# A change to a kernel

A Trainium2 kernel in Tile for eight cores. Each change is traced through the code before it is run; then its result is given, and at the end why.

## The reference

~~~python
import numpy as np
import jax
import jax.numpy as jnp
def _softmax(x, axis=-1):
    return jax.nn.softmax(x, axis=axis)
def _gelu(x):
    return jax.nn.gelu(x, approximate=True)
def _silu(x):
    return jax.nn.silu(x)
def _sigmoid(x):
    return jax.nn.sigmoid(x)
def _layernorm(x, axis=-1, eps=1e-05):
    m = jnp.mean(x, axis=axis, keepdims=True)
    v = jnp.var(x, axis=axis, keepdims=True)
    return (x - m) / jnp.sqrt(v + eps)
def _scatter_add(tgt, idx, src, axis=0):
    return tgt.at[idx].add(src)
def _segment_sum(src, seg, n):
    return jax.ops.segment_sum(src, seg, n)
kernel_name = 'mk_seq_preln_d1_jaxref_r8_34f60e'
def setup_float32(seed: int=0):
    np.random.seed(seed)
    _w = jnp.asarray
    def _L0_attn_setup():
        import jax, jax.numpy as jnp
        import numpy as np
        EPS = 1e-05
        NUM_HEADS = 16
        FEATURE_DIM = 16
        CHUNK = 64
        def _phi(x):
            f = x.shape[-1]
            return (x[..., :, None] * x[..., None, :]).reshape(*x.shape[:-1], f * f)
        key = jax.random.key(0)
        ks = jax.random.split(key, 5)
        b, l, d = (4, 256, 128)
        h, f = (NUM_HEADS, FEATURE_DIM)
        hd = d // h
        scale = 0.02
        return {'hidden_states': jax.random.normal(ks[0], (b, l, d), jnp.float32), 'Wq': jax.random.normal(ks[1], (d, h * f), jnp.float32) * scale, 'Wk': jax.random.normal(ks[2], (d, h * f), jnp.float32) * scale, 'Wv': jax.random.normal(ks[3], (d, h * hd), jnp.float32) * scale, 'Wo': jax.random.normal(ks[4], (h * hd, d), jnp.float32) * scale}
    _L0_attn_in = _L0_attn_setup()
    def _L0_ffn_setup():
        import jax, jax.numpy as jnp
        import numpy as np
        B, S, D, E, K = (4, 256, 128, 8, 2)
        H = 4 * D
        key = jax.random.key(0)
        ks = jax.random.split(key, 4)
        sc = lambda n: 1.0 / np.sqrt(n)
        return {'x': jax.random.normal(ks[0], (B, S, D), jnp.float32), 'gate_w': jax.random.normal(ks[1], (D, E), jnp.float32) * sc(D), 'gate_b': jnp.zeros((E,), jnp.float32), 'w1': jax.random.normal(ks[2], (E, D, H), jnp.float32) * sc(D), 'b1': jnp.zeros((E, H), jnp.float32), 'w2': jax.random.normal(ks[3], (E, H, D), jnp.float32) * sc(H), 'b2': jnp.zeros((E, D), jnp.float32)}
    _L0_ffn_in = _L0_ffn_setup()
    _d = {'L0_attn_hidden_states': _L0_attn_in['hidden_states'], 'L0_attn_Wq': _L0_attn_in['Wq'], 'L0_attn_Wk': _L0_attn_in['Wk'], 'L0_attn_Wv': _L0_attn_in['Wv'], 'L0_attn_Wo': _L0_attn_in['Wo'], 'L0_ffn_gate_w': _L0_ffn_in['gate_w'], 'L0_ffn_gate_b': _L0_ffn_in['gate_b'], 'L0_ffn_w1': _L0_ffn_in['w1'], 'L0_ffn_b1': _L0_ffn_in['b1'], 'L0_ffn_w2': _L0_ffn_in['w2'], 'L0_ffn_b2': _L0_ffn_in['b2']}
    _x0 = _d['L0_attn_hidden_states']
    _d['L0_attn_hidden_states'] = jax.random.normal(jax.random.fold_in(jax.random.key(0), 1), (16, 256, 128), dtype=_x0.dtype)
    del _x0
    return _d
def reference_float32(L0_attn_hidden_states, L0_attn_Wq, L0_attn_Wk, L0_attn_Wv, L0_attn_Wo, L0_ffn_gate_w, L0_ffn_gate_b, L0_ffn_w1, L0_ffn_b1, L0_ffn_w2, L0_ffn_b2):
    def _L0_attn_ref(hidden_states, Wq, Wk, Wv, Wo):
        import jax, jax.numpy as jnp
        import numpy as np
        EPS = 1e-05
        NUM_HEADS = 16
        FEATURE_DIM = 16
        CHUNK = 64
        def _phi(x):
            f = x.shape[-1]
            return (x[..., :, None] * x[..., None, :]).reshape(*x.shape[:-1], f * f)
        b, l, d = hidden_states.shape
        h, f = (NUM_HEADS, FEATURE_DIM)
        hd = d // h
        q = (hidden_states @ Wq).reshape(b, l, h, f).transpose(0, 2, 1, 3)
        k = (hidden_states @ Wk).reshape(b, l, h, f).transpose(0, 2, 1, 3)
        v = (hidden_states @ Wv).reshape(b, l, h, hd).transpose(0, 2, 1, 3)
        q = q * f ** (-0.5)
        n = l // CHUNK
        qc = q.reshape(b, h, n, CHUNK, f)
        kc = k.reshape(b, h, n, CHUNK, f)
        vc = v.reshape(b, h, n, CHUNK, hd)
        phi_q = _phi(qc)
        phi_k = _phi(kc)
        mask = jnp.tril(jnp.ones((CHUNK, CHUNK), dtype=q.dtype))
        def step(carry, inp):
            S, z = carry
            pq, pk, qi, ki, vi = inp
            inter_o = jnp.einsum('bhcf,bhfd->bhcd', pq, S)
            inter_z = jnp.einsum('bhcf,bhf->bhc', pq, z)
            A = jnp.einsum('bhcf,bhsf->bhcs', qi, ki) ** 2 * mask
            intra_o = jnp.einsum('bhcs,bhsd->bhcd', A, vi)
            intra_z = A.sum(-1)
            o = (inter_o + intra_o) / (inter_z + intra_z + EPS)[..., None]
            S = S + jnp.einsum('bhcf,bhcd->bhfd', pk, vi)
            z = z + pk.sum(2)
            return ((S, z), o)
        f2 = f * f
        S0 = jnp.zeros((b, h, f2, hd), q.dtype)
        z0 = jnp.zeros((b, h, f2), q.dtype)
        xs = (jnp.moveaxis(phi_q, 2, 0), jnp.moveaxis(phi_k, 2, 0), jnp.moveaxis(qc, 2, 0), jnp.moveaxis(kc, 2, 0), jnp.moveaxis(vc, 2, 0))
        _, o = jax.lax.scan(step, (S0, z0), xs)
        o = jnp.moveaxis(o, 0, 2).reshape(b, h, l, hd)
        o = o.transpose(0, 2, 1, 3).reshape(b, l, h * hd)
        return o @ Wo
    def _L0_ffn_ref(x, gate_w, gate_b, w1, b1, w2, b2):
        import jax, jax.numpy as jnp
        import numpy as np
        B, S, D, E, K = (4, 256, 128, 8, 2)
        H = 4 * D
        Bx, Sx, Dx = x.shape
        n_exp = w1.shape[0]
        logits = jnp.einsum('bsd,de->bse', x, gate_w) + gate_b
        scores = jax.nn.softmax(logits, axis=-1)
        topk_s, topk_i = jax.lax.top_k(scores, K)
        onehot = jax.nn.one_hot(topk_i, n_exp, dtype=scores.dtype)
        dispatch = jnp.einsum('bske,bsk->bse', onehot, topk_s)
        xf = x.reshape(-1, Dx)
        wf = dispatch.reshape(-1, n_exp)
        out = jnp.zeros_like(xf)
        for i in range(n_exp):
            wi = wf[:, i:i + 1]
            h = jax.nn.relu(xf * wi @ w1[i] + b1[i])
            y = h @ w2[i] + b2[i]
            out = jnp.where(wi > 0, y, out)
        return out.reshape(Bx, Sx, Dx)
    x = L0_attn_hidden_states
    x = x + _L0_attn_ref(_layernorm(x, axis=-1), L0_attn_Wq, L0_attn_Wk, L0_attn_Wv, L0_attn_Wo)
    x = x + _L0_ffn_ref(_layernorm(x, axis=-1), L0_ffn_gate_w, L0_ffn_gate_b, L0_ffn_w1, L0_ffn_b1, L0_ffn_w2, L0_ffn_b2)
    return x
_drawn_inputs = setup_float32
def setup_float32(seed=0):
    import zlib
    import numpy as np
    out = dict(_drawn_inputs(seed))
    spreads = {'L0_ffn_gate_b': (0.0, 0.1), 'L0_ffn_b1': (0.0, 0.1), 'L0_ffn_b2': (0.0, 0.1)}
    factors = {}
    for name, (base, spread) in spreads.items():
        noise = np.random.default_rng([zlib.crc32(name.encode()), seed]).standard_normal(out[name].shape)
        drawn = base * np.exp(spread * noise) if base else spread * noise
        out[name] = jnp.asarray(drawn.astype(out[name].dtype))
    for name, factor in factors.items():
        out[name] = (out[name] * factor).astype(out[name].dtype)
    return out
def setup_inputs():
    return {k: jnp.asarray(v).astype(jnp.bfloat16) for k, v in setup_float32(0).items()}
def reference(**inputs):
    out = reference_float32(**{k: v.astype(jnp.float32) for k, v in inputs.items()})
    return jax.tree.map(lambda v: v.astype(jnp.bfloat16), out)
~~~

## The kernel

This version passes the check below. Lines that stand in the diff are not repeated here, as marked.

~~~python
import concourse.bass as bass
import concourse.tile as tile
from concourse import mybir
# ... lines 4 to 12 stand in the diff
    nc = tc.nc
    x = ins["L0_attn_hidden_states"]
    Wq, Wk, Wv, Wo = (ins["L0_attn_" + n] for n in ("Wq", "Wk", "Wv", "Wo"))
    gw, gb = ins["L0_ffn_gate_w"], ins["L0_ffn_gate_b"]
    w1, b1, w2, b2 = (ins["L0_ffn_" + n] for n in ("w1", "b1", "w2", "b2"))
    out = outs[0]
# ... lines 19 to 60 stand in the diff
            sl = mask[64 * hh : 64 * hh + 64, :]
# ... lines 62 to 110 stand in the diff
            for j in range(2):
                nc.vector.bn_stats(out=st[:, j, :], in_=src[:, j, :])
                nc.vector.bn_aggr(out=mv[:, j, :], in_=st[:, j, :])
            lg = wp.tile([128, 2], F32, name=name + "lg")
            rs = wp.tile([128, 2], F32, name=name + "rs")
# ... lines 116 to 126 stand in the diff
                nc.vector.tensor_scalar(
# ... lines 128 to 154 stand in the diff
                    nc.tensor.matmul(
# ... lines 156 to 162 stand in the diff
                    dst, lhsT=kbd[r, T, i].rearrange("r par t -> r (par t)"), rhs=qT[r, T, 64 * i : 256],
                    start=True, stop=True, tile_position=(32 * s, 0),
                )
            def square(dst, src, on_act):
                if on_act:
                    nc.scalar.activation(out=dst, in_=src, func=ACTF.Square)
# ... lines 169 to 190 stand in the diff
                    s = 2 * u + s2
                    for T in range(2):
                        score(T, s, 2, sc[:, s2, 192 * T + 64 : 192 * T + 192])
                        score(T, s, 3, sc[:, s2, 192 * T : 192 * T + 64])
# ... lines 195 to 203 stand in the diff
                for tt, lhs, i in (
                    (0, a1[:, 256:384], 0), (0, a1[:, 0:128], 1), (1, a1[:, 384:512], 0), (1, a1[:, 128:256], 1),
                    (1, a2[:, 128:256], 2), (1, a2[:, 0:128], 3),
                ):
                    nc.tensor.matmul(
# ... lines 209 to 214 stand in the diff
            )
            rec = wp.tile([128, 2, 16], F32, name="rec")
            nc.vector.reciprocal(out=rec[:], in_=den[:])
            o = wp.tile([128, 2, 16, 8], BF, name="o")
            for tt in range(2):
                nc.vector.tensor_tensor(
                    out=o[:, tt].rearrange("p (a c) e -> p a c e", c=2),
                    in0=pav[:, tt, :, 0:16].rearrange("p a (c e) -> p a c e", c=2),
# ... lines 223 to 340 stand in the diff
~~~

## The check

Each version is built for the chip and then run in the instruction-level simulator with its race detector on. The run must end, and the outputs must be finite and agree with the reference within bounds. A version can fail by a data race, a semaphore race, a deadlock, NaN or inf, wrong values, a read of memory that it has not written, or a refusal by the build. The simulator fills memory that was never written with NaN and refuses most reads of bytes that still belong to an earlier tile. Tile gives a tile its slot at its first write; tiles of one tag take their slots in the order in which the code first writes them, while other ready work may be reordered; a deadlock over slots is found when the kernel is built.

## Change 1, to the kernel above

~~~diff
--- before.py
+++ after.py
@@ -4,9 +4,12 @@
 BF = mybir.dt.bfloat16
 F32 = mybir.dt.float32
 U16 = mybir.dt.uint16
+F16 = mybir.dt.float16
+I32 = mybir.dt.int32
 ALU = mybir.AluOpType
 ACTF = mybir.ActivationFunctionType
 AX = mybir.AxisListType
+NS = 258
 def input_shard_spec():
     return {"L0_attn_hidden_states": (("core_a", "core_b", "hbm"), None, None)}
 def kernel(tc, ins, outs):
@@ -19,42 +22,48 @@
     with (
         tc.sbuf_pool(name="const", bufs=1) as cp,
         tc.sbuf_pool(name="work", bufs=2) as wp,
-        tc.sbuf_pool(name="hid", bufs=3) as hp,
-        tc.psum_pool(name="pg", bufs=4) as pg,
+        tc.psum_pool(name="pg", bufs=3) as pg,
+        tc.psum_pool(name="pa", bufs=1) as pa,
         tc.psum_pool(name="ps", bufs=2) as ps,
     ):
         nc.scalar.preload_act_table_set("natural_log_exp_and_others")
         x_sb = [cp.tile([128, 2, 128], BF, name=f"x{b}") for b in range(2)]
-        for b in range(2):
-            nc.sync.dma_start(out=x_sb[b][:], in_=x[b].rearrange("(p j) d -> p j d", j=2))
         wq_sb = cp.tile([128, 256], BF, name="wq")
         wk_sb = cp.tile([128, 256], BF, name="wk")
         wv_sb = cp.tile([128, 128], BF, name="wv")
         wo_sb = cp.tile([128, 136], BF, name="wo")
         gw_sb = cp.tile([128, 8], BF, name="gw")
         gb_sb = cp.tile([128, 8], BF, name="gb")
-        b1_sb = cp.tile([8, 512], BF, name="b1")
-        b2_sb = cp.tile([8, 128], BF, name="b2")
+        wr_sb = cp.tile([128, 8, 512], BF, name="wr")
+        b2_sb = cp.tile([128, 128], BF, name="b2")
         w1_sb = cp.tile([128, 8, 512], BF, name="w1")
         w2_sb = cp.tile([128, 8, 4, 128], BF, name="w2")
+        for b in range(2):
+            nc.sync.dma_start(out=x_sb[b][:], in_=x[b].rearrange("(p j) d -> p j d", j=2))
+        nc.scalar.dma_start(out=wq_sb[:], in_=Wq[:, :])
         nc.scalar.dma_start(out=wk_sb[:], in_=Wk[:, :])
-        nc.scalar.dma_start(out=wq_sb[:], in_=Wq[:, :])
         nc.sync.dma_start(out=wv_sb[:], in_=Wv[:, :])
+        nc.sync.dma_start(out=gw_sb[:], in_=gw[:, :])
         nc.sync.dma_start(out=wo_sb[:, 0:128], in_=Wo[:, :])
-        nc.sync.dma_start(out=gw_sb[:], in_=gw[:, :])
         nc.sync.dma_start(out=gb_sb[:], in_=gb[:].unsqueeze(0).to_broadcast([128, 8]))
-        nc.sync.dma_start(out=b1_sb[:], in_=b1[:, :])
-        nc.sync.dma_start(out=b2_sb[:], in_=b2[:, :])
-        for q in range(2):
-            nc.sync.dma_start(out=w1_sb[:, 4 * q : 4 * q + 4, :], in_=w1[4 * q : 4 * q + 4].rearrange("e d h -> d e h"))
-            nc.sync.dma_start(
-                out=w2_sb[:, 4 * q : 4 * q + 4], in_=w2[4 * q : 4 * q + 4].rearrange("e (p h) d -> p e h d", h=4)
-            )
         ident = cp.tile([128, 128], BF, name="ident")
         nc.gpsimd.memset(ident[:], 0.0)
         nc.gpsimd.affine_select(
             out=ident[:], in_=ident[:], compare_op=ALU.not_equal, fill=1.0, base=0, pattern=[[-1, 128]], channel_multiplier=1
         )
+        eps_t = cp.tile([128, 1], F32, name="eps")
+        nc.gpsimd.memset(eps_t[:], 1e-5)
+        par_t = cp.tile([128, 2], F32, name="par")
+        nc.vector.tensor_reduce(
+            out=par_t[:], in_=ident[:].rearrange("p (g a f) -> p a g f", a=2, f=16), axis=AX.XY, op=ALU.add
+        )
+        nc.vector.tensor_scalar(out=par_t[:], in0=par_t[:], scalar1=0.25, scalar2=None, op0=ALU.mult)
+        vbd = cp.tile([128, 2, 4, 8, 18], BF, name="vbd")
+        nc.gpsimd.memset(vbd[:], 0.0)
+        nc.gpsimd.memset(vbd[0:64, :, :, :, 16], 1.0)
+        nc.gpsimd.memset(vbd[64:128, :, :, :, 17], 1.0)
+        A1 = [cp.tile([128, 8, 512], BF, name=f"A1_{b}") for b in range(2)]
+        A2 = [cp.tile([128, 8, 256], BF, name=f"A2_{b}") for b in range(2)]
         mask = cp.tile([128, 64], BF, name="mask")
         nc.gpsimd.memset(mask[:], 1.0)
         for hh in range(2):
@@ -62,49 +71,57 @@
             nc.gpsimd.affine_select(
                 out=sl, in_=sl, compare_op=ALU.is_ge, fill=0.0, base=0, pattern=[[1, 64]], channel_multiplier=-1
             )
-        neghalf = cp.tile([128, 2], F32, name="neghalf")
-        nc.gpsimd.memset(neghalf[:], -0.5)
-        ones = cp.tile([128, 128], BF, name="ones")
-        nc.gpsimd.memset(ones[:], 1.0)
-        iota = cp.tile([128, 8], F32, name="iota")
-        nc.gpsimd.iota(iota[:], pattern=[[1, 8]], base=0, channel_multiplier=0, allow_small_or_imprecise_dtypes=True)
-        eps_t = cp.tile([128, 1], F32, name="eps")
-        nc.gpsimd.memset(eps_t[:], 1e-5)
-        A1 = [cp.tile([128, 8, 512], BF, name=f"A1_{b}") for b in range(2)]
-        A2 = [cp.tile([128, 8, 256], BF, name=f"A2_{b}") for b in range(2)]
-        vbd = cp.tile([128, 2, 4, 8, 18], BF, name="vbd")
         for b in range(2):
             nc.gpsimd.memset(A1[b][:, :, 0:64], 0.0)
             nc.gpsimd.memset(A2[b][:, :, 0:64], 0.0)
-        nc.gpsimd.memset(vbd[:], 0.0)
-        nc.gpsimd.memset(vbd[0:64, :, :, :, 16], 1.0)
-        nc.gpsimd.memset(vbd[64:128, :, :, :, 17], 1.0)
-        wkm = cp.tile([128, 2, 256], BF, name="wkm")
-        nc.gpsimd.memset(wkm[:], 0.0)
-        wk_v = wk_sb[:].rearrange("d (g par f) -> d g par f", par=2, f=16)
-        for par in range(2):
-            dst = wkm[:, par, :].rearrange("d (g par f) -> d g par f", par=2, f=16)
-            nc.vector.tensor_scalar(
-                out=dst[:, :, par, :], in0=wk_v[:, :, par, :], scalar1=0.25, scalar2=None, op0=ALU.mult
-            )
-        b1T = cp.tile([128, 4, 8], F32, name="b1T")
-        b1v = b1_sb[:].rearrange("e (p h) -> e p h", h=4)
-        tb = pg.tile([128, 4, 8], BF, name="g")
-        for h in range(4):
-            nc.tensor.transpose(tb[:, h, :], b1v[:, :, h], ident[0:8, 0:8])
-        nc.vector.tensor_copy(out=b1T[:], in_=tb[:])
-        tw = pg.tile([128, 128], BF, name="g")
-        nc.tensor.transpose(tw[:], wo_sb[:, 0:128], ident[:])
+        ones = cp.tile([128, 128], BF, name="ones")
+        nones = cp.tile([128, 128], BF, name="nones")
+        ntri = cp.tile([128, 128], BF, name="ntri")
+        iota = cp.tile([128, 8], F32, name="iota")
+        iotas = cp.tile([128, NS], F16, name="iotas")
+        oh = cp.tile([128, 2, 2, 128], BF, name="oh")
+        gc = cp.tile([128, 8], F32, name="gc")
+        gch = cp.tile([128, 8], BF, name="gch")
+        gcl = cp.tile([128, 8], BF, name="gcl")
+        gbf = cp.tile([128, 8], F32, name="gbf")
         woT = cp.tile([128, 128], BF, name="woT")
-        nc.vector.tensor_copy(out=woT[:], in_=tw[:])
-        tg = pg.tile([128, 16], F32, name="g")
-        nc.tensor.matmul(tg[:, 0:8], lhsT=woT[:], rhs=gw_sb[:], start=True, stop=True)
-        nc.tensor.matmul(tg[:, 8:16], lhsT=ones[:], rhs=gw_sb[:], start=True, stop=True)
-        nc.vector.tensor_copy(out=wo_sb[:, 128:136], in_=tg[:, 0:8])
-        gsum = cp.tile([128, 8], F32, name="gsum")
-        nc.vector.tensor_copy(out=gsum[:], in_=tg[:, 8:16])
-        gbf = cp.tile([128, 8], F32, name="gbf")
-        nc.vector.tensor_copy(out=gbf[:], in_=gb_sb[:])
+        def late_consts():
+            nc.gpsimd.memset(b2_sb[:], 0.0)
+            nc.sync.dma_start(out=w1_sb[127:128], in_=b1[:, :].unsqueeze(0))
+            nc.sync.dma_start(out=b2_sb[0:8, :], in_=b2[:, :])
+            for q in range(2):
+                es = slice(4 * q, 4 * q + 4)
+                nc.sync.dma_start(out=w1_sb[0:127, es, :], in_=w1[es, 0:127].rearrange("e d h -> d e h"))
+                nc.sync.dma_start(out=wr_sb[0:127, es, :], in_=w1[es, 127, :].unsqueeze(0).to_broadcast([127, 4, 512]))
+                nc.sync.dma_start(out=w2_sb[:, es], in_=w2[es].rearrange("e (p h) d -> p e h d", h=4))
+            nc.gpsimd.memset(ones[:], 1.0)
+            nc.gpsimd.memset(nones[:], -1.0)
+            nc.gpsimd.affine_select(
+                out=ntri[:], in_=nones[:], compare_op=ALU.is_ge, fill=0.0, base=0, pattern=[[-1, 128]], channel_multiplier=1
+            )
+            nc.gpsimd.iota(iota[:], pattern=[[1, 8]], base=0, channel_multiplier=0, allow_small_or_imprecise_dtypes=True)
+            nc.gpsimd.iota(iotas[:], pattern=[[1, NS]], base=-1, channel_multiplier=0, allow_small_or_imprecise_dtypes=True)
+            nc.gpsimd.memset(oh[:], 0.0)
+            for q in range(4):
+                es = slice(2 * q, 2 * q + 2)
+                nc.gpsimd.tensor_tensor(
+                    out=w1_sb[0:127, es, :], in0=w1_sb[0:127, es, :], in1=wr_sb[0:127, es, :], op=ALU.subtract
+                )
+        def gate_consts():
+            tg = pg.tile([128, 8], F32, name="g")
+            nc.tensor.matmul(tg[:], lhsT=ones[:], rhs=gw_sb[:], start=True, stop=True)
+            nc.vector.scalar_tensor_tensor(
+                out=gc[:], in0=tg[:], scalar=-1.0 / 128, in1=gw_sb[:], op0=ALU.mult, op1=ALU.add
+            )
+            nc.vector.tensor_copy(out=gch[:], in_=gc[:])
+            nc.vector.tensor_tensor(out=gcl[:], in0=gc[:], in1=gch[:], op=ALU.subtract)
+            tw = pg.tile([128, 128], BF, name="g")
+            nc.tensor.transpose(tw[:], wo_sb[:, 0:128], ident[:])
+            nc.vector.tensor_copy(out=woT[:], in_=tw[:])
+            tg2 = pg.tile([128, 8], F32, name="g")
+            nc.tensor.matmul(tg2[:], lhsT=woT[:], rhs=gch[:], start=True, stop=True)
+            nc.vector.tensor_copy(out=wo_sb[:, 128:136], in_=tg2[:])
+            nc.gpsimd.tensor_copy(out=gbf[:], in_=gb_sb[:])
         def stats(src, name):
             st = wp.tile([128, 2, 6], F32, name=name + "st")
             mv = wp.tile([128, 2, 2], F32, name=name + "mv")
@@ -116,11 +133,10 @@
             nc.scalar.activation(out=lg[:], in_=mv[:, :, 1], func=ACTF.Ln, bias=eps_t[:], scale=1.0)
             nc.scalar.activation(out=rs[:], in_=lg[:], func=ACTF.Exp, bias=0.0, scale=-0.5)
             return mv, rs
-        xsT = cp.tile([128, 2, 2, 128], BF, name="xsT")
-        msk = cp.tile([128, 2, 2, 8], U16, name="msk")
-        oh = cp.tile([128, 2, 2, 8], BF, name="oh")
         x2 = cp.tile([128, 2, 2, 128], F32, name="x2")
-        for b in range(2):
+        S = [{}, {}]
+        def stage_qkv(b):
+            st = S[b]
             mv, rs = stats(x_sb[b], "l1")
             xn = wp.tile([128, 2, 128], BF, name="xn")
             for j in range(2):
@@ -128,27 +144,31 @@
                     out=xn[:, j, :], in0=x_sb[b][:, j, :], scalar1=mv[:, j, 0:1], scalar2=rs[:, j : j + 1],
                     op0=ALU.subtract, op1=ALU.mult,
                 )
+            yield
             tp = pg.tile([128, 4, 128], BF, name="g")
             for j in range(2):
                 nc.tensor.transpose(tp[:, j, :], xn[:, j, :], ident[:])
+            for j in range(2):
                 nc.tensor.transpose(tp[:, 2 + j, :], x_sb[b][:, j, :], ident[:])
             xnT = wp.tile([128, 256], BF, name="xnT")
             nc.vector.tensor_copy(out=xnT[:].rearrange("d (p j) -> d j p", j=2), in_=tp[:, 0:2, :])
-            xrT = wp.tile([128, 2, 128], BF, name="xrT")
+            xrT = st["xrT"] = wp.tile([128, 2, 128], BF, name="xrT")
             nc.scalar.copy(out=xrT[:], in_=tp[:, 2:4, :])
-            qT = wp.tile([128, 2, 256], BF, name="qT")
+            yield
+            qT = st["qT"] = wp.tile([128, 2, 256], BF, name="qT")
             pq = pg.tile([128, 2, 256], F32, name="g")
             for T in range(2):
                 nc.tensor.matmul(pq[:, T, :], lhsT=wq_sb[:, 128 * T : 128 * T + 128], rhs=xnT[:], start=True, stop=True)
-            nc.vector.tensor_copy(out=qT[:], in_=pq[:])
-            kbd = wp.tile([128, 2, 4, 2, 64], BF, name="kbd")
-            for par in range(2):
-                pk = pg.tile([128, 2, 4, 64], F32, name="g")
-                for T in range(2):
-                    nc.tensor.matmul(
-                        pk[:, T], lhsT=wkm[:, par, 128 * T : 128 * T + 128], rhs=xnT[:], start=True, stop=True
-                    )
-                nc.scalar.copy(out=kbd[:, :, :, par, :], in_=pk[:])
+            nc.scalar.copy(out=qT[:], in_=pq[:])
+            kbd = st["kbd"] = wp.tile([128, 2, 4, 2, 64], BF, name="kbd")
+            pk = pg.tile([128, 2, 4, 64], F32, name="g")
+            for T in range(2):
+                nc.tensor.matmul(pk[:, T], lhsT=wk_sb[:, 128 * T : 128 * T + 128], rhs=xnT[:], start=True, stop=True)
+            nc.vector.tensor_scalar(
+                out=kbd[:, :, :, 0, :], in0=pk[:], scalar1=par_t[:, 0:1], scalar2=None, op0=ALU.mult
+            )
+            nc.scalar.activation(out=kbd[:, :, :, 1, :], in_=pk[:], func=ACTF.Copy, scale=par_t[:, 1:2])
+            yield
             pv = pg.tile([128, 4, 8, 2, 8], F32, name="g")
             for i in range(4):
                 for hh in range(2):
@@ -156,7 +176,10 @@
                         pv[64 * hh : 64 * hh + 64, i], lhsT=xnT[:, 64 * i : 64 * i + 64], rhs=wv_sb[:], start=True, stop=True,
                     )
             nc.vector.tensor_copy(out=vbd[0:64, b, :, :, 0:8], in_=pv[0:64, :, :, 0, :])
-            nc.scalar.copy(out=vbd[64:128, b, :, :, 8:16], in_=pv[64:128, :, :, 1, :])
+            nc.vector.tensor_copy(out=vbd[64:128, b, :, :, 8:16], in_=pv[64:128, :, :, 1, :])
+            yield
+        def stage_scores(b):
+            qT, kbd = S[b]["qT"], S[b]["kbd"]
             def score(T, s, i, dst):
                 r = slice(32 * s, 32 * s + 32)
                 nc.tensor.matmul(
@@ -169,22 +192,11 @@
                 else:
                     nc.vector.tensor_copy(out=dst, in_=src)
                     nc.vector.tensor_tensor(out=dst, in0=dst, in1=dst, op=ALU.mult)
-            def domask(ap):
+            def domask(ap, eng):
                 n = ap.shape[1:]
-                eng = nc.gpsimd
                 eng.tensor_tensor(
                     out=ap, in0=ap, in1=mask[:].unsqueeze(1).unsqueeze(1).to_broadcast([128, n[0], n[1], 64]), op=ALU.mult
                 )
-            for T in range(2):
-                for u in range(2):
-                    sc = ps.tile([128, 2, 512], F32, name="sc")
-                    for s2 in range(2):
-                        s = 2 * u + s2
-                        score(T, s, 0, sc[:, s2, 192:448])
-                        score(T, s, 1, sc[:, s2, 0:192])
-                    pr = slice(4 * T + 2 * u, 4 * T + 2 * u + 2)
-                    square(A1[b][:, pr, 64:512], sc[:, :, 0:448], on_act=not (u == 1 and T == 1))
-                    domask(A1[b][:, pr, 64:448].rearrange("p s (k c) -> p s k c", c=192)[:, :, :, 0:64])
             for u in range(2):
                 sc = ps.tile([128, 2, 512], F32, name="sc")
                 for s2 in range(2):
@@ -195,9 +207,27 @@
                 dst = A2[b][:].rearrange("p (T s) c -> p s T c", s=4)[:, 2 * u : 2 * u + 2, :, 64:256]
                 src = sc[:, :, 0:384].rearrange("p s (T c) -> p s T c", c=192)
                 for T in range(2):
-                    square(dst[:, :, T, :], src[:, :, T, :], on_act=(u == 0))
-                    domask(dst[:, :, T, 0:128].rearrange("p s (k c) -> p s k c", c=64))
-            pav = pg.tile([128, 2, 8, 18], F32, name="g")
+                    square(dst[:, :, T, :], src[:, :, T, :], on_act=not (u == 1 and b == 0))
+                for T in range(2):
+                    domask(dst[:, :, T, 0:128].rearrange("p s (k c) -> p s k c", c=64), nc.gpsimd if u == 0 else nc.vector)
+                yield
+            for T in range(2):
+                for u in range(2):
+                    sc = ps.tile([128, 2, 512], F32, name="sc")
+                    for s2 in range(2):
+                        s = 2 * u + s2
+                        score(T, s, 0, sc[:, s2, 192:448])
+                        score(T, s, 1, sc[:, s2, 0:192])
+                    pr = slice(4 * T + 2 * u, 4 * T + 2 * u + 2)
+                    square(A1[b][:, pr, 64:512], sc[:, :, 0:448], on_act=not (T == 0 and u == 1 and b == 0))
+                    domask(
+                        A1[b][:, pr, 64:448].rearrange("p s (k c) -> p s k c", c=192)[:, :, :, 0:64],
+                        nc.gpsimd if (T == 0 and u == 0) else nc.vector,
+                    )
+                    yield
+        def stage_post(b):
+            st = S[b]
+            pav = pa.tile([128, 2, 8, 18], F32, name="av")
             first = True
             for p8 in range(8):
                 a1, a2 = A1[b][:, p8, :], A2[b][:, p8, :]
@@ -209,6 +239,8 @@
                         pav[:, tt, p8, :], lhsT=lhs, rhs=vbd[:, b, i, p8, :], start=first, stop=True, skip_group_check=True
                     )
                     first = False
+                if p8 % 2 == 1 and p8 < 7:
+                    yield
             den = wp.tile([128, 2, 16], F32, name="den")
             nc.vector.tensor_scalar(
                 out=den[:].rearrange("p t (a c) -> p t a c", c=2), in0=pav[:, :, :, 16:18], scalar1=1e-5, scalar2=None, op0=ALU.add
@@ -223,118 +255,176 @@
                     in1=rec[:, tt, :].rearrange("p (a c) -> p a c", c=2).unsqueeze(3).to_broadcast([128, 8, 2, 8]),
                     op=ALU.mult,
                 )
+            yield
             po = pg.tile([128, 2, 128], BF, name="g")
             for tt in range(2):
                 nc.tensor.transpose(po[:, tt, :], o[:, tt].rearrange("p a e -> p (a e)"), ident[:])
             oT = wp.tile([128, 256], BF, name="oT")
             nc.vector.tensor_copy(out=oT[:].rearrange("d (t p) -> d t p", t=2), in_=po[:])
+            yield
             oTv = oT[:].rearrange("d (p j) -> d p j", j=2)
             pw = pg.tile([128, 2, 136], F32, name="g")
+            xrT = st["xrT"]
             for j in range(2):
                 nc.tensor.matmul(pw[:, j, :], lhsT=oTv[:, :, j], rhs=wo_sb[:], start=True, stop=False, skip_group_check=True)
-                nc.tensor.matmul(pw[:, j, 128:136], lhsT=xrT[:, j, :], rhs=gw_sb[:], start=False, stop=True, skip_group_check=True)
+                nc.tensor.matmul(pw[:, j, 128:136], lhsT=xrT[:, j, :], rhs=gch[:], start=False, stop=True, skip_group_check=True)
+                nc.tensor.matmul(pw[:, j, 128:136], lhsT=xrT[:, j, :], rhs=gcl[:], start=False, stop=True, skip_group_check=True)
             nc.vector.tensor_tensor(out=x2[:, b], in0=pw[:, :, 0:128], in1=x_sb[b][:], op=ALU.add)
             mv2, rs2 = stats(x2[:, b], "l2")
+            yield
             lg = wp.tile([128, 2, 8], F32, name="lgt")
             m8 = wp.tile([128, 2, 8], F32, name="m8")
             i8 = wp.tile([128, 2, 8], U16, name="i8")
-            nm = wp.tile([128, 2], F32, name="nm")
-            nc.vector.tensor_scalar(out=nm[:], in0=mv2[:, :, 0], scalar1=-1.0, scalar2=None, op0=ALU.mult)
             for j in range(2):
                 nc.vector.scalar_tensor_tensor(
-                    out=lg[:, j, :], in0=gsum[:], scalar=nm[:, j : j + 1], in1=pw[:, j, 128:136], op0=ALU.mult, op1=ALU.add
-                )
-                nc.vector.scalar_tensor_tensor(
-                    out=lg[:, j, :], in0=lg[:, j, :], scalar=rs2[:, j : j + 1], in1=gbf[:], op0=ALU.mult, op1=ALU.add
+                    out=lg[:, j, :], in0=pw[:, j, 128:136], scalar=rs2[:, j : j + 1], in1=gbf[:], op0=ALU.mult, op1=ALU.add
                 )
                 nc.vector.max_with_indices(m8[:, j, :], i8[:, j, :], lg[:, j, :])
+            yield
             ex = wp.tile([128, 2, 8], F32, name="ex")
             nc.vector.tensor_tensor(
                 out=ex[:], in0=m8[:], in1=m8[:, :, 0:1].to_broadcast([128, 2, 8]), op=ALU.subtract
             )
             nc.scalar.activation(out=ex[:], in_=ex[:], func=ACTF.Exp)
+            i2 = wp.tile([128, 2, 2], F32, name="i2")
+            nc.vector.tensor_copy(out=i2[:], in_=i8[:, :, 0:2])
+            idx = wp.tile([128, 2], F32, name="idx")
+            nc.vector.scalar_tensor_tensor(
+                out=idx[:], in0=ex[:, :, 1], scalar=0.0, in1=i2[:, :, 1], op0=ALU.is_gt, op1=ALU.mult
+            )
+            nc.vector.tensor_tensor(out=idx[:], in0=idx[:], in1=i2[:, :, 0], op=ALU.max)
+            idb = idx[:].unsqueeze(2).to_broadcast([128, 2, 8])
+            iob = iota[:].unsqueeze(1).to_broadcast([128, 2, 8])
+            le = wp.tile([128, 2, 8], BF, name="le")
+            nc.vector.tensor_tensor(out=le[:], in0=iob, in1=idb, op=ALU.is_ge)
+            ohb = oh[:, b, :, 0:8]
+            nc.vector.tensor_tensor(out=ohb, in0=iob, in1=idb, op=ALU.is_equal)
+            pp = pg.tile([128, 3, 8], F32, name="g")
+            for k, (mats) in enumerate((((ntri, 0), (nones, 1)), ((ntri, 1),), ())):
+                nc.tensor.matmul(pp[:, k, :], lhsT=ones[:], rhs=le[:, 0, :], start=(k == 0), stop=False, skip_group_check=True)
+                nc.tensor.matmul(pp[:, k, :], lhsT=ones[:], rhs=le[:, 1, :], start=False, stop=True, skip_group_check=True)
+                for m, j in mats:
+                    nc.tensor.matmul(pp[:, k, :], lhsT=m[:], rhs=ohb[:, j, :], start=False, stop=True, skip_group_check=True)
+            yield
             sm = wp.tile([128, 2], F32, name="sm")
             nc.vector.tensor_reduce(out=sm[:], in_=ex[:], axis=AX.X, op=ALU.add)
             nc.vector.reciprocal(out=sm[:], in_=sm[:])
-            i2 = wp.tile([128, 2, 2], F32, name="i2")
-            nc.vector.tensor_copy(out=i2[:], in_=i8[:, :, 0:2])
-            sv = wp.tile([128, 2, 2], F32, name="sv")
-            nc.vector.tensor_tensor(out=sv[:], in0=ex[:, :, 0:2], in1=sm[:].unsqueeze(2).to_broadcast([128, 2, 2]), op=ALU.mult)
+            nc.vector.tensor_tensor(out=sm[:], in0=sm[:], in1=rs2[:], op=ALU.mult)
             c = wp.tile([128, 2], F32, name="c")
-            nc.vector.tensor_tensor(out=c[:], in0=i2[:, :, 1], in1=i2[:, :, 0], op=ALU.is_gt)
-            nc.vector.scalar_tensor_tensor(out=c[:], in0=sv[:, :, 1], scalar=0.0, in1=c[:], op0=ALU.is_gt, op1=ALU.mult)
-            dd = wp.tile([128, 2, 2], F32, name="dd")
-            nc.vector.tensor_tensor(out=dd[:, :, 0], in0=sv[:, :, 1], in1=sv[:, :, 0], op=ALU.subtract)
-            nc.vector.tensor_tensor(out=dd[:, :, 1], in0=i2[:, :, 1], in1=i2[:, :, 0], op=ALU.subtract)
-            nc.vector.tensor_tensor(out=dd[:], in0=dd[:], in1=c[:].unsqueeze(2).to_broadcast([128, 2, 2]), op=ALU.mult)
-            nc.vector.tensor_tensor(out=dd[:, :, 0], in0=dd[:, :, 0], in1=sv[:, :, 0], op=ALU.add)
-            nc.vector.tensor_tensor(out=dd[:, :, 1], in0=dd[:, :, 1], in1=i2[:, :, 0], op=ALU.add)
+            nc.vector.tensor_tensor(out=c[:], in0=idx[:], in1=i2[:, :, 0], op=ALU.is_gt)
+            nc.vector.scalar_tensor_tensor(out=c[:], in0=ex[:, :, 1], scalar=-1.0, in1=c[:], op0=ALU.add, op1=ALU.mult)
             wsc = wp.tile([128, 2], F32, name="wsc")
-            nc.vector.tensor_tensor(out=wsc[:], in0=dd[:, :, 0], in1=rs2[:], op=ALU.mult)
+            nc.vector.scalar_tensor_tensor(out=wsc[:], in0=c[:], scalar=1.0, in1=sm[:], op0=ALU.add, op1=ALU.mult)
+            tmp = wp.tile([128, 2, 8], F32, name="tmp")
+            nc.vector.tensor_tensor(out=tmp[:], in0=pp[:, 0:2, :], in1=ohb, op=ALU.mult)
+            pos = wp.tile([128, 2], F32, name="pos")
+            nc.vector.tensor_reduce(out=pos[:], in_=tmp[:], axis=AX.X, op=ALU.add)
+            cnt = wp.tile([1, 8], I32, name="cnt")
+            nc.vector.tensor_scalar(out=cnt[:, 0:4], in0=pp[0:1, 2, 0:4], scalar1=1.0, scalar2=None, op0=ALU.add)
+            nc.vector.tensor_scalar(
+                out=cnt[:, 4:8], in0=pp[0:1, 2, 3:7], scalar1=-1.0, scalar2=float(NS - 1), op0=ALU.mult, op1=ALU.add
+            )
+            P = st["P"] = wp.tile([128, 2, NS], BF, name="P")
             xs = wp.tile([128, 2, 128], BF, name="xs")
+            nc.gpsimd.memset(xs[:, :, 127:128], 1.0)
             for j in range(2):
                 nc.vector.tensor_scalar(
-                    out=xs[:, j, :], in0=x2[:, b, j, :], scalar1=mv2[:, j, 0:1], scalar2=wsc[:, j : j + 1],
+                    out=xs[:, j, 0:127], in0=x2[:, b, j, 0:127], scalar1=mv2[:, j, 0:1], scalar2=wsc[:, j : j + 1],
                     op0=ALU.subtract, op1=ALU.mult,
                 )
-                nc.vector.tensor_scalar(
-                    out=msk[:, b, j, :], in0=iota[:], scalar1=dd[:, j, 1:2], scalar2=None, op0=ALU.is_equal
-                )
-                nc.vector.tensor_scalar(
-                    out=oh[:, b, j, :], in0=iota[:], scalar1=dd[:, j, 1:2], scalar2=None, op0=ALU.is_equal
-                )
-            pt = pg.tile([128, 2, 128], BF, name="g")
-            for j in range(2):
-                nc.tensor.transpose(pt[:, j, :], xs[:, j, :], ident[:])
-            nc.vector.tensor_copy(out=xsT[:, b], in_=pt[:])
-            pot = pg.tile([8, 2, 128], BF, name="g")
-            for j in range(2):
-                nc.tensor.transpose(pot[:, j, :], oh[:, b, j, :], ident[:])
-            ohT = wp.tile([8, 2, 128], BF, name="ohT")
-            nc.vector.tensor_copy(out=ohT[:], in_=pot[:])
-            pb = pg.tile([128, 2, 128], F32, name="g")
-            for j in range(2):
-                nc.tensor.matmul(pb[:, j, :], lhsT=ohT[:, j, :], rhs=b2_sb[:], start=True, stop=True)
-            nc.vector.tensor_tensor(out=x2[:, b], in0=pb[:], in1=x2[:, b], op=ALU.add)
-        acc = cp.tile([128, 4, 128], F32, name="acc")
-        nc.gpsimd.memset(acc[:], 0.0)
-        rhs = xsT[:].rearrange("d b j p -> d (b j p)")
-        for e in range(8):
-            hT = hp.tile([128, 4, 512], BF, name="hT")
-            for h in range(4):
-                ph = pg.tile([128, 512], F32, name="g")
-                lhs = w1_sb[:, e, :].rearrange("d (p h) -> d p h", h=4)[:, :, h]
-                nc.tensor.matmul(ph[:], lhsT=lhs, rhs=rhs, start=True, stop=True)
-                if h % 2 == 0:
-                    nc.scalar.activation(out=hT[:, h, :], in_=ph[:], func=ACTF.Relu, bias=b1T[:, h, e : e + 1])
+                nc.vector.tensor_scalar(out=P[:, j, :], in0=iotas[:], scalar1=pos[:, j : j + 1], scalar2=None, op0=ALU.is_equal)
+            yield
+            px = pg.tile([128, NS], F32, name="g")
+            for j in range(2):
+                nc.tensor.matmul(px[:], lhsT=xs[:, j, :], rhs=P[:, j, :], start=(j == 0), stop=(j == 1))
+            xsT = st["xsT"] = wp.tile([128, NS], BF, name="xsT")
+            nc.vector.tensor_copy(out=xsT[:], in_=px[:])
+            st["cnt"] = cnt
+            yield
+        def stage_ffn(b):
+            st = S[b]
+            xsT, cnt, P = st["xsT"], st["cnt"], st["P"]
+            _, vals = nc.values_load_multi_w_load_instructions(
+                cnt[0:1, 0:8], engines=[mybir.EngineType.PE], min_val=1, max_val=NS - 1,
+                skip_runtime_bounds_check_because="token counts plus one",
+            )
+            srs = [nc.tensor.shape_register(8 * b + e) for e in range(8)]
+            nc.tensor.move_shape(srs[0:4], [[(1, v)] for v in vals[0:4]])
+            nc.tensor.move_shape(srs[4:8], [[(-1, v)] for v in vals[4:8]])
+            def cols(ap, e):
+                return (ap[:, 0:NS] if e < 4 else ap[:, NS - 1 :: -1]).shape_from_register(srs[e])
+            order = (3, 2, 1, 0, 4, 5, 6, 7)
+            hT = wp.tile([128, 4, NS], BF, name="hT")
+            w1v = w1_sb[:].rearrange("d e (p h) -> d e p h", h=4)
+            for u in range(2):
+                ph = ps.tile([128, 2, 512], F32, name="sc")
+                for hh in range(2):
+                    h = 2 * u + hh
+                    for e in order:
+                        nc.tensor.matmul(
+                            cols(ph[:, hh, 0:NS], e), lhsT=w1v[:, e, :, h], rhs=cols(xsT[:], e),
+                            start=True, stop=True, skip_group_check=True,
+                        )
+                if u == 0:
+                    nc.scalar.activation(out=hT[:, 0:2, :], in_=ph[:, :, 0:NS], func=ACTF.Relu)
                 else:
-                    nc.vector.tensor_scalar(
-                        out=hT[:, h, :], in0=ph[:], scalar1=b1T[:, h, e : e + 1], scalar2=0.0, op0=ALU.add, op1=ALU.max
-                    )
-            py = ps.tile([128, 4, 128], F32, name="sc")
-            for jj in range(4):
+                    nc.vector.tensor_scalar(out=hT[:, 2:4, :], in0=ph[:, :, 0:NS], scalar1=0.0, scalar2=None, op0=ALU.max)
+                yield
+            pt = pg.tile([128, 3, 2, 128], BF, name="g")
+            for cc in range(2):
+                for j in range(2):
+                    nc.tensor.transpose(pt[:, cc, j, :], P[:, j, 1 + 128 * cc : 129 + 128 * cc], ident[:])
+            for j in range(2):
+                nc.tensor.transpose(pt[:, 2, j, :], oh[:, b, j, :], ident[:])
+            PT = wp.tile([128, 3, 2, 128], BF, name="PT")
+            nc.scalar.copy(out=PT[:], in_=pt[:])
+            py = pg.tile([128, NS], F32, name="g")
+            for e in order:
                 for h in range(4):
                     nc.tensor.matmul(
-                        py[:, jj, :], lhsT=hT[:, h, 128 * jj : 128 * jj + 128], rhs=w2_sb[:, e, h, :],
-                        start=(h == 0), stop=(h == 3),
+                        cols(py[:], e), lhsT=w2_sb[:, e, h, :], rhs=cols(hT[:, h, :], e),
+                        start=(h == 0), stop=True, skip_group_check=True,
                     )
-            nc.vector.copy_predicated(
-                out=acc[:],
-                mask=msk[:].rearrange("p b j e -> p (b j) e")[:, :, e : e + 1].to_broadcast([128, 4, 128]),
-                data=py[:],
-            )
-        mine = cp.tile([128, 2, 256], BF, name="mine")
-        nc.vector.tensor_tensor(
-            out=mine[:].rearrange("p b (j d) -> p (b j) d", j=2), in0=acc[:], in1=x2[:].rearrange("p b j d -> p (b j) d"), op=ALU.add
-        )
-        every = cp.tile([128, 8, 512], BF, name="every")
-        with tc.collective(replica_groups=[list(range(8))], shared_outs=[every[:]], sems=1) as cc:
-            (recv,) = cc.sems
-            cc.remote_dma_broadcast_einops(
-                every[:], mine[:].rearrange("p b f -> p (b f)"), remote_sem=recv, repeat="R p f -> S p R f"
-            )
-            cc.wait_inc(recv, 16, acquire=[every[:]])
-        nc.sync.dma_start(
-            out=out.rearrange("(r b) (p j) d -> p (r b) (j d)", b=2, j=2),
-            in_=every[:].rearrange("p r (b f) -> p (r b) f", b=2),
-        )
+            yT = wp.tile([128, 256], BF, name="yT")
+            nc.vector.tensor_copy(out=yT[:], in_=py[:, 1:257])
+            yield
+            pz = pg.tile([128, 2, 128], BF, name="g")
+            for cc in range(2):
+                nc.tensor.transpose(pz[:, cc, :], yT[:, 128 * cc : 128 * cc + 128], ident[:])
+            y = wp.tile([128, 2, 128], BF, name="y")
+            nc.vector.tensor_copy(out=y[:], in_=pz[:])
+            po = pg.tile([128, 2, 128], F32, name="g")
+            for j in range(2):
+                nc.tensor.matmul(po[:, j, :], lhsT=PT[:, 2, j, :], rhs=b2_sb[:], start=True, stop=False)
+                for cc in range(2):
+                    nc.tensor.matmul(po[:, j, :], lhsT=PT[:, cc, j, :], rhs=y[:, cc, :], start=False, stop=(cc == 1))
+            mine = st["mine"] = cp.tile([128, 256], BF, name=f"mine{b}")
+            nc.vector.tensor_tensor(
+                out=mine[:].rearrange("p (j d) -> p j d", j=2), in0=po[:], in1=x2[:, b], op=ALU.add
+            )
+            yield
+        def gather(b):
+            every = cp.tile([128, 8, 256], BF, name=f"every{b}")
+            with tc.collective(replica_groups=[list(range(8))], shared_outs=[every[:]], sems=1) as cc:
+                (recv,) = cc.sems
+                cc.remote_dma_broadcast_einops(every[:], S[b]["mine"][:], remote_sem=recv, repeat="R p f -> S p R f")
+                cc.wait_inc(recv, 16, acquire=[every[:]])
+            nc.sync.dma_start(
+                out=out.rearrange("(r b) (p j) d -> b p r (j d)", b=2, j=2)[b], in_=every[:]
+            )
+        def run(*gens):
+            gens = list(gens)
+            while gens:
+                for g in list(gens):
+                    if next(g, "end") == "end":
+                        gens.remove(g)
+        run(stage_qkv(0))
+        late_consts()
+        run(stage_scores(0))
+        run(stage_qkv(1))
+        gate_consts()
+        run(stage_post(0), stage_scores(1))
+        run(stage_ffn(0), stage_post(1))
+        gather(0)
+        run(stage_ffn(1))
+        gather(1)
~~~

### Trace

1. Hunks in order.
- Head: adds F16, I32 and `NS = 258`.
- Pools: `hid` goes, `pg` drops from 4 to 3 buffers, `pa` (1 buffer) is added.
- Loads: b1 goes into row 127 of `w1_sb`, `wr_sb` is new, `b2_sb` grows to 128 rows.
- Constants: `par_t` replaces `wkm`; `ntri`, `nones`, `iotas`, `gc/gch/gcl` and a wider `oh` are added.
- The body becomes generators `stage_qkv`, `stage_scores`, `stage_post`, `stage_ffn`, interleaved by `run`.
- MoE: tokens are sorted by expert through `P`, and matmul widths come from shape registers.
- One collective becomes two, with `every0` and `every1`.

2. PSUM space. `sc` is 2*512*4 = 4096 bytes, so two banks by 2 buffers = 4. `pg` takes 3 and `pa` 1, which makes exactly 8. Largest `g` tiles: `pq`, `pk` and `pv` at 2048 bytes; `pt` is 3*2*128*2 = 1536; `pw` is 2*136*4 = 1088; `px` and `py` are 1032. Each fits one bank.

3. Can three `g` slots lock up under interleaving? The tiles held over a yield are `pw` (read again for `lg`) and `pp` (read for `tmp` and `cnt`). In `run(stage_post(0), stage_scores(1))` the partner allocates only `sc`. In `run(stage_ffn(0), stage_post(1))`, `stage_ffn` takes `pt, py` in round 3 and `pz, po` in round 4, while post 1 is in its p8 loop and `den`. Its `po` comes in round 5, `pw` in round 6, `pp` in round 8, after the ffn generator is exhausted. No tile waits on a later `g`. `pav` is allocated once per batch, and batch 0's last read (`o`) stands before batch 1's first write. The `wp` tags are each taken at most twice with 2 buffers, so nothing is reused there.

4. The parity trick. `ident` viewed `(g a f)` with a=2, f=16 and summed over g, f gives 1 in column a where (p//16)%2 == a, then times 0.25. `kbd[..., 0, :]` and `[..., 1, :]` are `pk` times those columns: the same zeros and the 16^-0.5 factor that `wkm` supplied. VectorE and ScalarE both read the `pk` bank; these are ordinary tile accesses, so same-bank accesses are serialized. A per-partition scale on ACTIVATE is a stated operand form.

5. First-layer weights: is dropping feature 127 sound? `w1_sb[0:127]` becomes w1[d] - w1[127]; the row of `xs` before scaling sums to zero, so the missing feature is minus the sum of the rest. Row 127 holds b1, and `xs[:, :, 127:128]` is 1.0. The subtraction reads only `wr_sb[0:127]`, which the DMAs write in both halves. Row 127 of `wr_sb` is never read. Sound, up to bf16 rounding.

6. Gate. `gc` is gw minus its column mean, split into `gch + gcl`; x meets both, the attention part only `gch` through `wo_sb[:, 128:136]`. The mean term therefore vanishes and `rs2` scales the rest, plus `gbf`. `pw` j=0 starts with a full 136-column start, then adds to 128:136; j=1's start clears the bits of the bank only after j=0 is complete, so no sum is lost. `scalar_tensor_tensor` on `tg` has one PSUM input, as the Trainium skill requires of VectorE.

7. Selection. `idx` is the larger of i0 and i1 (i1 only when ex1 > 0), matching the reference's last overwrite. `c` is ex1 - 1 when idx > i0, so (c+1)*sm is the chosen score times rs2. ex0 is 1 by construction.

8. Positions. `ntri[p, m]` is -1 for p >= m. For j=0: C_e minus own-expert tokens at p >= m in j=0 minus all of j=1, giving a 0-based rank. For j=1 only `(ntri, 1)` subtracts, so earlier j=0 tokens count. Slots 0..255 meet `iotas`, which begins at -1, so `P` columns 1..256 are used and columns 0 and 257 stay zero. In `pp` only the first matmul has start=True; the later groups find clear bits and overwrite, the idiom that the Trainium skill's PSUM page allows for disjoint columns.

9. Do the dynamic widths cover `ph` and `py`? cnt[0:4] = C_e + 1, cnt[4:8] = 257 - C_{e-1} for e = 4..7. Take C = 30, 60, 100, 130, 160, 190, 220, 256. e=3 writes 0..130, e=2 0..100, e=1 0..60, e=0 0..30. e=4 runs from 257 down 127 columns to 131, e=5 (97) to 161, e=6 (67) to 191, e=7 (37) to 221. All 258 columns are written and each ends with its own expert. Extremes C_3 = 0 or 256 give 1 and 257 columns, inside min_val and max_val.

10. Accumulation in `py`: h=0 starts, h=1..3 add over the same columns. The next expert's start clears the bits of the whole bank, not data, and finished columns outside its range are not written again. Columns inside are overwritten at h=0 and rebuilt. `hT[:, :, 0:NS]` is wholly written by the two relu reads.

11. Return path. `PT[:, cc, j, :]` maps slots to tokens, and `yT = py[:, 1:257]` drops the dummies. `oh[:, b, j, :]` is 128 wide: zeros from `nc.gpsimd.memset(oh[:], 0.0)`, columns 0:8 written later. `b2_sb` rows 8..127 are memset before the DMA, so no NaN enters the K=128 product. In `po`, j=0 ends before j=1's start.

12. Shape registers and loads: `cnt` is written by VectorE from partition 0 before the PE load, and batches use registers 0..7 and 8..15, so no overwrite between them. The builder's register limits are not printed. Negative steps come from `ap[:, NS - 1 :: -1]`, whose 258 entries stay inside the tile.

13. Two collectives. Each opens its own `sems=1` context and its own `every{b}` tile; `cc.wait_inc(recv, 16, acquire=[every[:]])` keeps the earlier count for one broadcast from each core. Can a fast peer's second broadcast meet the first wait? Each increments the `recv` of its own context, on a different tile. The code of `tc.collective` is not printed, so physical reuse is undecided. The store view `b p r (j d)` at [b] is [128, 8, 256], matching `every`.

14. No certain fault emerges. The riskiest access is the read of `ph[:, :, 0:NS]` after register-sized writes; cnt[0:4] = C_e + 1 together with 257 - C_{e-1} closes it. Remaining doubt lies in shape-register legality and the paired collectives. A pass is the forecast.

Verdict before the run: it passes the check (chance of passing: 77 in 100).

### Result

The version passed the check.

## Why change 1 passed

A near version gave wrong values:

~~~text
AssertionError: relative error 1.984817e-01 > 2e-2
assert 0.19848173498429503 < 0.02
~~~

From that version to this one (the hunks that bear on the fault; 5 others are left out):

~~~diff
--- before.py
+++ after.py
@@ -87,11 +87,11 @@
         woT = cp.tile([128, 128], BF, name="woT")
         def late_consts():
-            nc.gpsimd.memset(b1_sb[:], 0.0)
             nc.gpsimd.memset(b2_sb[:], 0.0)
-            nc.sync.dma_start(out=b1_sb[0:8, :], in_=b1[:, :])
+            nc.sync.dma_start(out=w1_sb[127:128], in_=b1[:, :].unsqueeze(0))
             nc.sync.dma_start(out=b2_sb[0:8, :], in_=b2[:, :])
             for q in range(2):
                 es = slice(4 * q, 4 * q + 4)
-                nc.sync.dma_start(out=w1_sb[:, es, :], in_=w1[es].rearrange("e d h -> d e h"))
+                nc.sync.dma_start(out=w1_sb[0:127, es, :], in_=w1[es, 0:127].rearrange("e d h -> d e h"))
+                nc.sync.dma_start(out=wr_sb[0:127, es, :], in_=w1[es, 127, :].unsqueeze(0).to_broadcast([127, 4, 512]))
                 nc.sync.dma_start(out=w2_sb[:, es], in_=w2[es].rearrange("e (p h) d -> p e h d", h=4))
             nc.gpsimd.memset(ones[:], 1.0)
@@ -322,7 +327,8 @@
             P = st["P"] = wp.tile([128, 2, NS], BF, name="P")
             xs = wp.tile([128, 2, 128], BF, name="xs")
+            nc.gpsimd.memset(xs[:, :, 127:128], 1.0)
             for j in range(2):
                 nc.vector.tensor_scalar(
-                    out=xs[:, j, :], in0=x2[:, b, j, :], scalar1=mv2[:, j, 0:1], scalar2=wsc[:, j : j + 1],
+                    out=xs[:, j, 0:127], in0=x2[:, b, j, 0:127], scalar1=mv2[:, j, 0:1], scalar2=wsc[:, j : j + 1],
                     op0=ALU.subtract, op1=ALU.mult,
                 )
@@ -366,7 +366,4 @@
                             start=True, stop=True, skip_group_check=True,
                         )
-                    nc.tensor.matmul(
-                        ph[:, hh, 0:NS], lhsT=b1v[:, :, h], rhs=ohT[:], start=False, stop=True, skip_group_check=True
-                    )
                 if u == 0:
                     nc.scalar.activation(out=hT[:, 0:2, :], in_=ph[:, :, 0:NS], func=ACTF.Relu)
@@ -387,5 +386,4 @@
                         start=(h == 0), stop=True, skip_group_check=True,
                     )
-            nc.tensor.matmul(py[:], lhsT=b2_sb[:], rhs=ohT[:], start=False, stop=True, skip_group_check=True)
             yT = wp.tile([128, 256], BF, name="yT")
             nc.vector.tensor_copy(out=yT[:], in_=py[:, 1:257])
@@ -398,6 +396,7 @@
             po = pg.tile([128, 2, 128], F32, name="g")
             for j in range(2):
+                nc.tensor.matmul(po[:, j, :], lhsT=PT[:, 2, j, :], rhs=b2_sb[:], start=True, stop=False)
                 for cc in range(2):
-                    nc.tensor.matmul(po[:, j, :], lhsT=PT[:, cc, j, :], rhs=y[:, cc, :], start=(cc == 0), stop=(cc == 1))
+                    nc.tensor.matmul(po[:, j, :], lhsT=PT[:, cc, j, :], rhs=y[:, cc, :], start=False, stop=(cc == 1))
             mine = st["mine"] = cp.tile([128, 256], BF, name=f"mine{b}")
             nc.vector.tensor_tensor(
~~~

The easiest place to break is PSUM accumulation. In `stage_ffn` each expert's first matmul into a bank has `start=True`, and the Trainium skill's PSUM page says such a write clears the written-bits of the whole 2 KiB bank, not only its own columns. A later `start=False` write adds where a bit is set and overwrites where it is clear.

The near version did exactly that. `lhsT=b1v[:, :, h], rhs=ohT[:], start=False` came after all eight experts in `ph`, and `lhsT=b2_sb[:], rhs=ohT[:], start=False` after them in `py`. The last start is expert 7's, so only its columns keep set bits. With the trace's sample counts those are 221 to 257: columns 0 to 220 of `ph` keep only the product with b1, and the same columns of `py` only the product with b2. The values are finite but wrong, which fits "relative error 1.984817e-01"; the message names no column.

The passing version adds nothing across experts. b1 sits in row 127 of `w1_sb` against the 1.0 in `xs[:, :, 127:128]`. b2 opens the `po` group with `start=True, stop=False`, and the two `PT` matmuls add over the same 128 columns. Within `py`, h=1..3 follow h=0 of one expert over one column range.

The trace in hindsight. Step 10 decided it: a start clears the whole bank's bits, and finished columns are not written again. Steps 5 and 11 put the biases outside that hazard, though no step spells out what a trailing bias add would do. Recounted: widths 127, 97, 67 and 37 reach columns 131, 161, 191 and 221, and the banks add up to 4 + 3 + 1 = 8. The pass settles, for the simulator, step 12's doubt over shape registers and step 13's over the two collectives; both rested on code that is not printed. Neither was run on a chip.

To carry over. When several `start=True` groups share a PSUM bank and quadrant on overlapping or neighbouring columns, check that no `start=False` write that is meant to add falls on columns not written since the last start there, since there it overwrites instead.
